# A change to a kernel

A Trainium2 kernel in raw Bass. Each change is traced through the code before it is run; then its result is given, and at the end why.

## The inputs

From the reference program:

~~~python
kernel_name = 'mk_audio_tower_d1_tok_audfeat256_r4_9af0e5'
~~~

The reference program's inputs, by name, type and shape:

~~~text
x: float32 [128, 125, 64]
L0_tok_w: float32 [5, 1, 64]
L0_tok_b: float32 [64]
L0_tok_gamma: float32 [64]
L0_tok_beta: float32 [64]
L0_tok_alpha: float32 [64]
L0_attn_A_log: float32 [16]
L0_attn_D_param: float32 [64]
L0_attn_scale: float32 [64]
L0_attn_W_dt: float32 [64, 64]
L0_attn_b_dt: float32 [64]
L0_attn_W_B: float32 [16, 64]
L0_attn_b_B: float32 [16]
L0_attn_W_C: float32 [16, 64]
L0_attn_b_C: float32 [16]
L0_ffn_Wr: float32 [64, 64]
L0_ffn_br: float32 [64]
L0_ffn_W1: float32 [64, 64, 128]
L0_ffn_b1: float32 [64, 128]
L0_ffn_W2: float32 [64, 128, 64]
L0_ffn_b2: float32 [64, 64]
~~~

## The kernel

This version passes the check below. Parts that the changes do not touch are left out, as marked.

~~~python
from contextlib import ExitStack
import concourse.bass as bass
from concourse import mybir
F32 = mybir.dt.float32
I32 = mybir.dt.int32
U32 = mybir.dt.uint32
U8 = mybir.dt.uint8
BF16 = mybir.dt.bfloat16
ALU = mybir.AluOpType
ACT = mybir.ActivationFunctionType
ET = mybir.EngineType
AX_X = mybir.AxisListType.X
P = 128
T_IN = 125
C = 64
TAPS = 5
L = 63
GL = 7
# ... lines 19 to 31 left out
S = L + 1
DC = 16
NDC = C // DC
U = DC * S
BANK = 512
E = 64
HID = 128
TOK = P * L
ROW = 68
SHARES = ((0, 16), (16, 40), (40, L))
UNIT = 4
UNITS = [-(-(z - a + E // 2) // UNIT) for a, z in SHARES]
PAIRS = [UNIT * n for n in UNITS]
UROWS = 2 * UNIT * P
QG = 8
NQ = -(-L // QG)
QP = 2
OUTS = [(a, min(a + 8, 56)) for a in range(0, 56, 8)] + [(56, 60), (60, L)]
PARTS = ((0, 8), (8, 16), (16, 24), (24, 40), (40, L))
QN = 3
EPS_GN = 0.001
EPS_LN = 1e-05
DT_MIN = 1e-19
DT_RESTART = 1e18
# ... lines 56 to 70 stand in the diff
LAG = 16
EVERY = 2
# ... lines 73 to 79 stand in the diff
    return [i < z for z in bounds[1:]].index(True)
def pairs_of(i):
    h = share_at(STEP0, i)
    d = i - STEP0[h]
    return range(PAIR0[h] + 2 * d, PAIR0[h] + min(2 * d + 2, PAIRS[h]))
def in_share(n):
    return n - PAIR0[share_at(PAIR0, n)]
def step_of(n):
    return STEP0[share_at(PAIR0, n)] + in_share(n) // 2
def eight(g):
    return slice(PL * g, min(PL * (g + 1), L))
def span_of(g):
    return slice(QG * g, min(QG * (g + 1), L))
def part_of(g):
    return [QG * g < z for a, z in PARTS].index(True)
# ... lines 95 to 100 stand in the diff
    return UNIT0[share_at(PAIR0, n)] + in_share(n) // UNIT
class Chain:
    def __init__(self, eng, sem, at=0):
        self.eng, self.sem, self.at = eng, sem, at
    def link(self, ins):
        ins.then_inc(self.sem, 1)
        self.at = self.at + 1
        self.eng.wait_ge(self.sem, self.at)
def build(nc, x, w, b, gamma, beta, alpha, A_log, D_param, scale, W_dt, b_dt, W_B, b_B, W_C, b_C,
          Wr, br, W1, b1, W2, b2, out):
    sorted_rows, expert_out = ([nc.dram_tensor(f"{name}{k}", (UNITS[k] * UROWS, C), F32, kind="Internal").ap()
                                for k in range(len(SHARES))] for name in ("sorted_rows", "expert_out"))
    packed = nc.dram_tensor("packed", (E, P, WROW), F32, kind="Internal").ap()
    with ExitStack() as ctx:
        def sb(name, shape, dt=F32):
            return ctx.enter_context(nc.sbuf_tensor(name, shape, dt))
        def sem(name):
            return ctx.enter_context(nc.semaphore(name))
        XPAIRS = L + 2
        x_w1 = sb("x_w1", [P, XPAIRS * P])
        hg = sb("hg", [P, L, C])
# ... lines 122 to 128 left out
        ident = sb("ident", [P, P])
# ... lines 130 to 145 left out
        pad_rows = sb("pad_rows", [P, 2 * UNIT * C])
# ... lines 147 to 165 left out
        b2w = sb("b2w", [P, P])
# ... lines 167 to 172 left out
        wtap = hh_ring[:, 4, BANK:BANK + TAPS * C].rearrange("p (k d) -> p k d", d=C)
        ctmp = hh_ring[:, 4, 0:GL * C].rearrange("p (l d) -> p l d", d=C)
        gtmp = hh_flat[:, 0:2 * SL * C].rearrange("p (k l d) -> p k l d", k=2, d=C)
        h_gamma = xt[:, 0:L * C].rearrange("p (l d) -> p l d", d=C)
        xn_flat = xp1[:, :, :].rearrange("p l r -> p (l r)")
        xn = xn_flat[:, 0:(L + 1) * C].rearrange("p (l d) -> p l d", d=C)
        uP = x_w1[:, 0:PUT * PL // 2 * P].rearrange("p (k n) -> p k n", k=PUT)
        w_flat = w_ring[:, :, :].rearrange("p k n -> p (k n)")
        tmp = xt[:, 0:C * S]
        tmp3 = tmp.rearrange("p (d s) -> p d s", s=S)
        dt3 = dt.rearrange("p (d s) -> p d s", s=S)
        one_hot = hh_flat[:, 0:L * E].bitcast(BF16).rearrange("p (c l e) -> p c l e", c=2, e=E)
        picked = w_flat[:, 0:2 * QG * E]
        row_i = w_flat[:, 2 * QG * E:2 * QG * E + 8 * L].bitcast(I32).rearrange("p (k c l) -> p k c l", k=4, c=2)
        nT = xt[:, 0:3 * BANK].rearrange("p (k n) -> p k n", k=3)
        comb = [v.rearrange("p (l e) -> p l e", e=E) for v in (us_lg[:, 0:(L + 1) * E], hh_flat[:, 0:(L + 1) * E])]
        cT = w_flat[:, 0:2 * BANK].rearrange("p (k n) -> p k n", k=2)
        o = XRING * 2 * WROW
        w_places = [v[:, 2 * WROW * k:2 * WROW * (k + 1)].rearrange("p (t n) -> p t n", t=2)
                    for v, count in ((x_w1, XRING), (dt_t, 10), (bc[:, :, :].rearrange("p n s -> p (n s)"), 5))
                    for k in range(count)]
# ... lines 194 to 204 stand in the diff
        def banks(a, n):
            return ps[:, a:a + n, :].rearrange("p k n -> p (k n)")
        s_x = [sem(f"s_x{g}") for g in range(NG)]
        s_settled = sem("s_settled")
        s_xready = sem("s_xready")
        s_vecs = sem("s_vecs")
        s_wcol = sem("s_wcol")
        s_wproj = sem("s_wproj")
        s_moew = sem("s_moew")
        s_pack = sem("s_pack")
        s_padw = sem("s_padw")
        s_zero = sem("s_zero")
        s_pool = sem("s_pool")
        s_ident = sem("s_ident")
        s_consts = sem("s_consts")
        s_wconv = sem("s_wconv")
        s_xT = sem("s_xT")
        s_xTc = sem("s_xTc")
# ... lines 223 to 275 left out
        s_ln2 = sem("s_ln2")
        s_squares = sem("s_squares")
        s_hot = sem("s_hot")
        s_cnt = sem("s_cnt")
        s_cntc = sem("s_cntc")
        s_rank = sem("s_rank")
        s_pick = sem("s_pick")
        s_tot = sem("s_tot")
        s_te = sem("s_te")
        s_off = sem("s_off")
        s_teT = sem("s_teT")
        s_tei = sem("s_tei")
        s_slot = sem("s_slot")
        s_disp = [sem(f"s_disp{k}") for k in range(len(SHARES))]
        s_rows = [sem(f"s_rows{k}") for k in range(RING)]
        s_win = [sem(f"s_win{k}") for k in range(WRING)]
        s_pstep = sem("s_pstep")
        s_astep = sem("s_astep")
# ... lines 294 to 304 stand in the diff
        def h_buf(k, n=1):
            return hh_ring[:, k % 4:k % 4 + n, :].rearrange("p k (d s) -> p k d s", s=S)[:, :, :, 1:S]
        def hc_buf(k, n=1):
            return hc_ring[:, k % 4:k % 4 + n, :].rearrange("p k (d s) -> p k d s", s=S)[:, :, :, 1:S]
        def w_buf(k, n=1):
# ... lines 310 to 315 stand in the diff
            h = share_at(UNIT0, n)
            u = n - UNIT0[h]
            eng.dma_start(rows_in[:, n % RING].rearrange("p q n -> p (q n)"),
                          sorted_rows[h][u * UROWS:(u + 1) * UROWS, :].rearrange("(p t) r -> p (t r)", t=2 * UNIT)
                          ).then_inc(s_rows[n % RING], 16)
        def first_block(i):
            a = GL * (i + NGQ) + (i > 0)
            return a, GL * (i + NGQ + 1) + 1 - a
        def settle(eng):
            eng.sem_inc(s_settled, 1)
        def experts(engine, g):
            return nc.values_load_multi_w_load_instructions(te[0:1, bass.ds(g, IDS)], engines=[engine],
                                                            min_val=0, max_val=(E - 1) * BLOCK,
                                                            skip_runtime_bounds_check_because="te is a count of experts, "
                                                            "clamped to E - 1, times the bytes of a block")[1]
        block = ctx.enter_context(nc.Block())
        @block.sync
        def _(sp):
# ... lines 334 to 336 left out
            for g in range(NG):
                a, z = cut[g] * C, cut[g + 1] * C
                sp.dma_start(x_w1[:, P + a:P + z], flat[:, a:z]).then_inc(s_x[g], 16)
# ... lines 340 to 344 left out
            for g in range(NG):
                sp.wait_ge(s_x[g], 16)
                sp.sem_inc(s_xready, 1)
            sp.wait_ge(s_pool, 5)
            for k in range(len(SHARES)):
                sp.dma_start(sorted_rows[k].rearrange("(p j t) r -> p j (t r)", p=P, t=2 * UNIT),
                             pad_rows[:, :].unsqueeze(1).broadcast_to([P, UNITS[k], 2 * UNIT * C])
# ... lines 352 to 361 left out
            for t in range(2):
                sp.dma_start(b2w[t * C:(t + 1) * C, t * C:(t + 1) * C], b2).then_inc(s_b2, 16)
            blocks = packed.rearrange("e p n -> (e p n)").bitcast(U8)
            def load_weights(h, q, es):
                n = PAIR0[h] + q
                if n >= WRING:
                    sp.wait_ge(s_dstep, dve_rounds(step_of(n - WRING) + 1))
# ... lines 369 to 381 left out
            for g, (a, z) in enumerate(OUTS):
                sp.wait_ge(s_fin, g + 1)
                sp.dma_start(out[:, a:z, :], hg[:, a:z, :]).then_inc(s_out, 16)
            sp.wait_ge(s_out, 16 * len(OUTS))
        @block.gpsimd
        def _(pool):
            ch = Chain(pool, s_pool)
            ch.link(pool.memset(ident[:, :], 0.0))
            ch.link(pool.memset(ident2[:, :], 0.0))
            pool.affine_select(out=ident[:, :], in_=ident[:, :], compare_op=ALU.not_equal, fill=1.0, base=0,
# ... lines 392 to 403 left out
            blocks = x_w1[:, :].rearrange("p (m h d) -> p m h d", h=2, d=C)
            def conv_here(g):
                a = GL * g
                y = hg[:, a:a + GL, :]
                for k in range(TAPS):
# ... lines 409 to 412 left out
                    if k > 0:
                        ch.link(pool.tensor_tensor(y, y, ctmp, ALU.add))
                pool.wait_ge(s_vecs, 16 * 6)
                pool.tensor_tensor(y, y, vecs[:, 0:1, :].broadcast_to([P, GL, C]), ALU.add).then_inc(s_yq, 1)
            def by_gamma(g):
                span = slice(GL * g, GL * (g + 1))
# ... lines 419 to 422 left out
                pool.tensor_tensor(h_gamma[:, span, :], hg[:, span, :], vecs[:, 1:2, :].broadcast_to([P, GL, C]), ALU.mult
# ... lines 424 to 431 left out
            def rest(n):
                m = slab(n)
                pool.wait_ge(s_neg, n + 1)
                pool.tensor_tensor(hg[:, m, :], hg[:, m, :], gtmp[:, n % 2, 0:m.stop - m.start, :], ALU.add
                                   ).then_inc(s_hn, 1)
            def normalise(g):
# ... lines 438 to 440 left out
                ch.link(pool.tensor_tensor(xn[:, m, :], hg[:, m, :], scale, ALU.mult))
                pool.tensor_tensor(xn[:, m, :], xn[:, m, :], shift, ALU.add).then_inc(s_lnq, 1)
# ... lines 443 to 467 left out
            def inverse_times_u(c):
                span = slice(c * U, (c + 1) * U)
                pool.wait_ge(s_newton, c)
                pool.tensor_tensor(up[:, span], tmp[:, span], us_lg[:, span], ALU.mult).then_inc(s_up, 1)
# ... lines 472 to 495 left out
            pool.wait_ge(s_us, NSL)
            for c in range(1, NDC):
                inverse_times_u(c)
            with pool.Fori(0, NDC - 1) as c:
                chunk(c, False)
            chunk(NDC - 1, True)
            def normalise2(g):
                m = slice(span_of(g).stop - QN, span_of(g).stop)
                scale, shift = (lsm[:, i, m].unsqueeze(2).broadcast_to([P, QN, C]) for i in (5, 6))
                pool.wait_ge(s_nmr, part_of(g) + 1)
                ch.link(pool.tensor_tensor(xn[:, m, :], hg[:, m, :], scale, ALU.mult))
                pool.tensor_tensor(xn[:, m, :], xn[:, m, :], shift, ALU.add).then_inc(s_ln2q, 1)
            for g in range(QP):
                normalise2(g)
            pool.wait_ge(s_padw, 16 * len(SHARES))
            def keep_pace(d):
                if d in GROUP_AT:
                    pool.wait_ge(s_hot, GROUP_AT[d])
                if d in OFFSETS_AT:
# ... lines 515 to 522 stand in the diff
                        keep_pace(2 * span_of(g).start + c * (span_of(g).stop - span_of(g).start) + l - span_of(g).start)
                        pool.indirect_dma_start(
                            out=sorted_rows[h], out_offset=bass.IndirectOffsetOnAxis(ap=slot_i[:, c, l:l + 1], axis=0),
                            in_=xn[:, l, :], in_offset=None).then_inc(s_disp[h], 16)
            for g in groups_of(0):
                pool.wait_ge(s_slot, g + 1)
                send(0, g)
            for h in range(1, len(SHARES)):
                pool.wait_ge(s_slot, len(groups_of(0)) + h)
                for g in groups_of(h):
                    send(h, g)
            for h in range(len(SHARES)):
                for j in range(YRING):
                    pool.wait_ge(s_st[j], 16 * ((STEP0[h + 1] + YRING - 1 - j) // YRING))
                for g, (a, z) in enumerate(OUTS):
                    if not SHARES[h][0] <= a < SHARES[h][1]:
                        continue
                    for c, y in enumerate((y1, y2)):
                        for l in range(a, z):
# ... lines 542 to 547 left out
        def _(pe):
            def x_transposes(i):
# ... lines 550 to 552 left out
                for j in range(n):
                    last = pe.transpose(t[:, j * P:(j + 1) * P], x_w1[:, (a + j) * P:(a + j + 1) * P], ident[:, :])
# ... lines 555 to 580 left out
            pe.transpose(ps[:, 0, 0:NPROJ], wst[:, :], ident[0:NPROJ, 0:NPROJ]).then_inc(s_wT, 1)
# ... lines 582 to 593 left out
            for g in range(NPL):
# ... lines 595 to 598 left out
                for j in range(PL // 2):
                    a = (PL * g + 2 * j) * C
                    last = pe.transpose(ps[:, g % 2, j * P:(j + 1) * P], xn_flat[:, a:a + P], ident[:, :])
# ... lines 602 to 606 left out
            def ssm_sums(c, last):
                pe.wait_ge(s_h2, c + H2_CR)
                half = DC // 2
                for k in range(-1, N - 1 if last else N):
# ... lines 611 to 615 left out
                    for i in range(2):
                        ins = pe.matmul(ps[:, i, :], ident[:, :], src[:, i * BANK:(i + 1) * BANK],
                                        start=(k < 0), stop=(k == (N - 2 if last else N - 1)), skip_group_check=True)
                    ins.then_inc(s_add, 1)
                    if k < 0:
                        for i in range(2):
                            pe.matmul(ps[:, i, :].rearrange("p (d s) -> p d s", s=S)[:, :, 1:S], ident[:, :],
                                      hg[:, :, bass.ds(c * DC + i * half, half)].rearrange("p l d -> p d l"),
# ... lines 624 to 641 left out
            def transposes_of(g):
                pe.wait_ge(s_ln2, g + 1)
                pe.wait_ge(s_ln2q, min(g + 1, QP))
                for j in range(QG // 2):
                    l = QG * g + 2 * j
                    last = pe.transpose(ps[:, 0, j * P:(j + 1) * P], xn[:, l:l + 2, :].rearrange("p l d -> p (l d)"),
                                        ident[:, :])
# ... lines 649 to 705 left out
            def tiles_of(h):
                pe.wait_ge(s_te, h + 1)
                pe.transpose(ps[0:1, 3, 2 * E:2 * E + P], tile_e[:, h:h + 1], ident[:, :]).then_inc(s_teT, 1)
# ... lines 709 to 720 left out
                        logits_of(g + 2)
                totals_of(h)
                counts_of(h, gs[-1])
                for g in gs[:-1]:
                    offsets_of(h, g)
                ranks_of(h, gs[-1])
                offsets_of(h, gs[-1])
                if h + 1 < len(SHARES):
                    for g in (gs[-1] + 1, gs[-1] + 2):
                        transposes_of(g)
                        logits_of(g)
                        if g == gs[-1] + 1:
                            tiles_of(h)
                else:
                    tiles_of(h)
            pe.wait_ge(s_tei, len(SHARES))
            def rows_T(i):
                for j, n in enumerate(pairs_of(i)):
# ... lines 739 to 745 stand in the diff
                for n in pairs_of(i):
# ... lines 747 to 762 stand in the diff
                if k >= LATE:
                    pe.wait_ge(s_dstep, k - 2 * LAG_H + 1)
                    last = outputs(k - LATE)
                if LAG_H <= k < STEP0[-1] + LAG_H:
# ... lines 767 to 794 stand in the diff
            act.dma_start(wcol[0:C, 1:2], w[2, 0, :].rearrange("(c a) -> c a", a=1)).then_inc(s_wcol, 16)
            act.dma_start(wcol[C:P, 2:3], w[1, 0, :].rearrange("(c a) -> c a", a=1)).then_inc(s_wcol, 16)
            act.dma_start(wcol[0:C, 2:3], w[0, 0, :].rearrange("(c a) -> c a", a=1)).then_inc(s_wcol, 16)
            act.dma_start(wtap.rearrange("p k d -> p (k d)"), w.rearrange("k a c -> a (k c)").broadcast_to([P, TAPS * C])
                          ).then_inc(s_wtap, 16)
            for i, v in enumerate((b, gamma, beta, alpha, D_param, scale)):
                act.dma_start(vecs[:, i, :], v.rearrange("(a c) -> a c", a=1).broadcast_to([P, C])
                              ).then_inc(s_vecs, 16)
            for i, (v, a) in enumerate(((b_dt, 0), (b_B, C), (b_C, C + N))):
                act.dma_start(b_proj[:, a:a + (C, N, N)[i]], v.rearrange("(a c) -> a c", a=1).broadcast_to([P, (C, N, N)[i]])
                              ).then_inc(s_bproj, 16)
            act.dma_start(a_log[:, :], A_log.rearrange("(a c) -> a c", a=1).broadcast_to([P, N])
                          ).then_inc(s_aexp, 16)
            act.preload_act_table_set("sqrt_and_others")
            for i in range(NGP):
                a, n = first_block(i)
                act.wait_ge(s_xT, i + 1)
                act.activation(xt[:, a * P:(a + n) * P], banks(2 * (i % 3), 2)[:, 0:n * P], ACT.Copy).then_inc(s_xTc, 1)
            act.wait_ge(s_wT, 1)
            act.wait_ge(s_zero, 5)
            for v in range(2):
                half = slice(v * C, (v + 1) * C)
                act.activation(wcat[half, v * NPROJ:(v + 1) * NPROJ], ps[half, 0, 0:NPROJ], ACT.Copy).then_inc(s_wcat, 1)
# ... lines 818 to 823 left out
            def normalise(g):
                act.wait_ge(s_nm, PL * g // SL + 1)
                for l in range(PL * g, eight(g).stop - PN):
                    last = act.activation(xn[:, l, :], hg[:, l, :], ACT.Identity, scale=lsm[:, 5, l:l + 1],
                                          bias=lsm[:, 6, l:l + 1])
                last.then_inc(s_ln, 1)
            def uP_copy(g):
# ... lines 831 to 833 left out
                act.activation(uP[:, g % PUT, :], ps[:, g % 2, :], ACT.Copy).then_inc(s_uTc, 1)
# ... lines 835 to 873 left out
            def sum_out(c):
                act.wait_ge(s_add, (c + 1) * (N + 1) + ADD_CR)
                settle(act)
                act.activation(hg[:, :, bass.ds(c * DC, DC)].rearrange("p l d -> p d l"),
                               banks(0, 2).rearrange("p (d s) -> p d s", s=S)[:, :, 1:S], ACT.Copy
                               ).then_inc(s_h2, 1)
            def skip(c, j):
                d = c * DC + j
                act.activation(hh_ring[:, 4, j * S:(j + 1) * S], us3[:, d, :], ACT.Copy, scale=vecs[:, 4, d:d + 1]
# ... lines 883 to 912 left out
            def std(c):
                span = slice(*PARTS[c])
                act.wait_ge(s_stat, c + 1)
                act.activation(lsm[:, 4, span], lsm[:, 3, span], ACT.Sqrt, scale=1.0 / C, bias=eps[:, 1:2]
                               ).then_inc(s_std, 1)
            def norm(g):
                act.wait_ge(s_nmr, part_of(g) + 1)
                for l in range(QG * g, span_of(g).stop - (QN if g < QP else 0)):
                    last = act.activation(xn[:, l, :], hg[:, l, :], ACT.Identity, scale=lsm[:, 5, l:l + 1],
                                          bias=lsm[:, 6, l:l + 1])
                last.then_inc(s_ln2, 1)
            def nT_copy(g):
# ... lines 925 to 927 left out
                act.activation(nT[:, g % 3, :], ps[:, 0, :], ACT.Copy).then_inc(s_uTc, 1)
            def logits_copy(g):
                n = span_of(g).stop - QG * g
                act.wait_ge(s_lg, g + 1)
                act.activation(logits[:, span_of(g), :], ps[:, 2, 0:n * E].rearrange("p (l e) -> p l e", e=E),
                               ACT.Copy).then_inc(s_lgc, 1)
            def counts_copy(g, n):
                act.wait_ge(s_cnt, g + 1)
                act.activation(counts[:, g % 2, 0:n * E], ps[:, 3, 0:n * E], ACT.Copy).then_inc(s_cntc, 1)
# ... lines 937 to 948 left out
                for g in gs[:-1]:
                    if g + 2 <= gs[-1]:
                        norm(g + 2)
                    counts_copy(g, 2)
                    if g + 2 <= gs[-1]:
                        nT_copy(g + 2)
                        logits_copy(g + 2)
                counts_copy(gs[-1], 1)
                if h + 1 < len(SHARES):
                    std(3 + h)
                    if h > 0:
                        norm(gs[-1] + 1)
                    nT_copy(gs[-1] + 1)
                    logits_copy(gs[-1] + 1)
                    norm(gs[-1] + 2)
                    nT_copy(gs[-1] + 2)
                    logits_copy(gs[-1] + 2)
            act.wait_ge(s_ediff, 1)
# ... lines 967 to 976 stand in the diff
                q, m = in_share(pairs_of(i)[0]), len(pairs_of(i))
                act.wait_ge(s_dstep, dve_rounds(i + 1))
                rows = expert_out[share_at(STEP0, i)].rearrange("(u p t) d -> u p t d", p=P, t=2 * UNIT)
                act.dma_start(rows[q // UNIT, :, 2 * (q % UNIT):2 * (q % UNIT) + 2 * m, :],
                              y_e[:, i % YRING, 0:m].rearrange("p q t d -> p (q t) d")).then_inc(s_st[i % YRING], 16)
            def rows_of_unit(u):
                if u in UNIT0:
                    h = UNIT0.index(u)
                    act.wait_ge(s_disp[h], 16 * 2 * (SHARES[h][1] - SHARES[h][0]))
                load_rows(act, u)
            def next_rows(i):
                d = i + 1
                u = d // (UNIT // 2) - 1 + RING
                if d % (UNIT // 2) == 0 and u < UNIT0[-1]:
                    rows_of_unit(u)
            for v in range(RING):
                rows_of_unit(v)
            for k in range(STEP0[-1] + LAG_H):
                act.wait_ge(s_pstep, k + 1)
                if k < STEP0[-1]:
# ... lines 997 to 1002 stand in the diff
                if k > LATE:
# ... lines 1004 to 1014 stand in the diff
            dve.memset(x_w1[:, 0:P], 0.0).then_inc(s_zero, 1)
            dve.memset(xt[:, 0:P], 0.0).then_inc(s_zero, 1)
            dve.memset(xt[:, (L + 1) * P:(L + 2) * P], 0.0).then_inc(s_zero, 1)
            dve.memset(x_w1[:, P + T_IN * C:(L + 2) * P], 0.0).then_inc(s_zero, 1)
            dve.memset(wcat[:, :], 0.0).then_inc(s_zero, 1)
            dve.memset(wr[:, :], 0.0).then_inc(s_zero, 1)
            dve.memset(b2w[:, :], 0.0).then_inc(s_zero, 1)
            for s, n in ((s_h, H_CR), (s_hcp, HCP_CR), (s_g, G_CR), (s_h2, H2_CR),
                         (s_add, ADD_CR)):
                dve.sem_inc(s, n)
            dve.memset(wcol[C:P, 0:1], 0.0).then_inc(s_dve, 1)
            dve.memset(eps[:, 0:1], EPS_GN).then_inc(s_dve, 1)
            dve.memset(eps[:, 1:2], EPS_LN).then_inc(s_dve, 1)
            dve.memset(eps[:, 2:3], 1.0).then_inc(s_dve, 1)
            dve.memset(dt.rearrange("p (d s) -> p d s", s=S)[:, :, 0:1], DT_RESTART).then_inc(s_dve, 1)
            dve.memset(bc[:, :, 0:1], 0.0).then_inc(s_dve, 1)
            ch.at = 6
            ch.link(dve.memset(xn[:, L, :], 0.0))
            ch.link(dve.memset(w_flat.rearrange("p (k s) -> p k s", s=S)[:, :, 0:1], 0.0))
# ... lines 1034 to 1039 left out
            for g in (2, 3, 4, 0, 5, 6, 7, 1, 8):
                if g == 7:
                    dve.wait_ge(s_xTc, 5)
                    dve.tensor_copy(ps[:, 2, 2 * C:3 * C], vecs[:, 2, :]).then_inc(s_dve, 1)
                    dve.tensor_scalar(ps[:, 2, C:2 * C], vecs[:, 3, :], -1.0, None, ALU.add).then_inc(s_dve, 1)
                y = hg[:, GL * g:GL * (g + 1), :]
                if g >= NGQ:
                    i = g - NGQ
                    dve.wait_ge(s_conv, i + 1)
                    dve.tensor_tensor(y, ps[:, 6 + i % 2, 0:GL * C].rearrange("p (l d) -> p l d", d=C),
                                      vecs[:, 0:1, :].broadcast_to([P, GL, C]), ALU.add).then_inc(s_y, 1)
# ... lines 1051 to 1065 left out
            def group_norm(n):
                m, w = slab(n), slab(n).stop - slab(n).start
                h, t = hg[:, m, :], gtmp[:, n % 2, 0:w, :]
# ... lines 1069 to 1075 left out
            def statistics(n):
                m = slab(n)
                dve.wait_ge(s_hn, n + 1)
                for l in range(m.start, m.stop):
                    dve.bn_stats(lstat[:, l, :], hg[:, l, :]).then_inc(s_dve, 1)
# ... lines 1081 to 1083 left out
                dve.tensor_tensor(both[:, m, :], lstat[:, m, 1:3], odd[:, m, :], ALU.add).then_inc(s_dve, 1)
# ... lines 1085 to 1090 left out
                dve.tensor_tensor(lsm[:, 3, m], lsm[:, 1, m], both[:, m, 1], ALU.add).then_inc(s_var, 1)
# ... lines 1092 to 1097 left out
            def projected(g):
# ... lines 1099 to 1101 left out
                for i, (k0, k1, w) in enumerate(cuts):
                    a = 1 + PL * g + 4 * k0
                    span = slice(a, a + (k1 - k0) * w)
                    bias = b_proj[:, :].unsqueeze(2).unsqueeze(3).broadcast_to([P, NPROJ, k1 - k0, w])
                    dve.tensor_tensor(dt3[:, :, span].rearrange("p n (k m) -> p n k m", m=w), t[:, 0:C, k0:k1, 0:w],
                                      bias[:, 0:C], ALU.add).then_inc(s_dve, 1)
                    ch.at = ch.at + 1
                    last = dve.tensor_tensor(bc[:, :, span].rearrange("p n (k m) -> p n k m", m=w), t[:, C:NPROJ, k0:k1, 0:w],
                                             bias[:, C:NPROJ], ALU.add)
# ... lines 1111 to 1144 left out
            def delta(c):
                d = parts[c][1]
                dve.wait_ge(s_lnp, c + 1)
                dve.scalar_tensor_tensor(out=d, in0=d, scalar=DT_MIN, in1=banks(6 - 2 * c, 2), op0=ALU.max, op1=ALU.add
                                         ).then_inc(s_dt, 1)
            def newton(c):
# ... lines 1151 to 1155 left out
                if c == 0:
                    ch.link(dve.scalar_tensor_tensor(out=r, in0=t, scalar=-2.0, in1=r, op0=ALU.add, op1=ALU.mult))
                    dve.tensor_tensor(v, r, u, ALU.mult).then_inc(s_up, 1)
                else:
                    dve.scalar_tensor_tensor(out=t, in0=t, scalar=-2.0, in1=r, op0=ALU.add, op1=ALU.mult
# ... lines 1161 to 1177 left out
            def ssm_chunk(c, last):
                for k in range(N):
# ... lines 1180 to 1184 left out
                    dve.scalar_tensor_tensor(out=wv, in0=body(dA), scalar=1.0, in1=wv, op0=ALU.add, op1=ALU.mult
# ... lines 1186 to 1190 left out
                    dve.tensor_tensor_scan(hh_ring[:, k % 4, :], dA, w_ring[:, k % 4, :], 0.0, ALU.mult, ALU.add
# ... lines 1192 to 1200 left out
            def sum_of(c):
                a, z = PARTS[c]
                dve.tensor_tensor(hg[:, a:z, (NDC - 1) * DC:C].rearrange("p l d -> p d l"),
                                  banks(0, 2).rearrange("p (d s) -> p d s", s=S)[:, :, 1 + a:1 + z],
                                  body(hc_ring[:, (N - 1) % 4, :])[:, :, a:z], ALU.add).then_inc(s_h2, 1)
# ... lines 1206 to 1208 left out
            def positions_of(c):
                a, z = PARTS[c]
                dve.wait_ge(s_h2, NDC - 1 + c + 1 + H2_CR)
                for l in range(a, z):
                    last = dve.bn_stats(lstat[:, l, :], hg[:, l, :])
                last.then_inc(s_dve, 1)
                ch.at = ch.at + 1
            def variance_of(c):
                dve.wait_ge(s_dve, ch.at)
                span = slice(*PARTS[c])
                even, odd = lstat[:, span, 1], lstat[:, span, 4]
                dve.tensor_tensor(lsm[:, 0, span], even, odd, ALU.add)
                dve.tensor_tensor(lsm[:, 2, span], lstat[:, span, 2], lstat[:, span, 5], ALU.add)
                ch.link(dve.tensor_tensor(lsm[:, 1, span], even, odd, ALU.subtract))
                ch.link(dve.scalar_tensor_tensor(out=lsm[:, 1, span], in0=lsm[:, 1, span], scalar=C / 4.0,
                                                 in1=lsm[:, 1, span], op0=ALU.mult, op1=ALU.mult))
                dve.tensor_tensor(lsm[:, 3, span], lsm[:, 1, span], lsm[:, 2, span], ALU.add).then_inc(s_stat, 1)
            def scales_of(c):
                span = slice(*PARTS[c])
                dve.wait_ge(s_std, c + 1)
                ch.link(dve.reciprocal(lsm[:, 5, span], lsm[:, 4, span]))
                dve.scalar_tensor_tensor(out=lsm[:, 6, span], in0=lsm[:, 0, span], scalar=-0.5, in1=lsm[:, 5, span],
# ... lines 1231 to 1234 left out
            for k, v in enumerate((ident, tri, ones)):
# ... lines 1236 to 1238 left out
            dve.sem_inc(s_squares, 1)
# ... lines 1240 to 1266 left out
            def offsets_of(h):
                dve.wait_ge(s_tot, h + 1)
                ch.link(dve.tensor_scalar(small_i[:, :], ps[:, 2, 0:E], float(P - 1), None, ALU.add))
# ... lines 1270 to 1272 left out
                ch.link(dve.tensor_tensor_scan(ends, tiles, zero, 0.0, ALU.add, ALU.add))
                dve.tensor_tensor(first_tile[:, :], ends, tiles, ALU.subtract).then_inc(s_off, 1)
            def slots_of(g):
# ... lines 1276 to 1285 left out
                ch.link(dve.tensor_reduce(top[:, 6:8, v], m, AX_X, ALU.add))
            def rows_of(a, z):
                i = row_i[:, :, :, a:z]
                ch.link(dve.tensor_copy(i[:, 0], top[:, 6:8, a:z]))
                dve.tensor_scalar(i[:, 1], i[:, 0], 7, 2 * UNIT - 1, ALU.logical_shift_right, ALU.bitwise_and)
# ... lines 1291 to 1294 left out
            def tiles_of(h):
                ch.link(dve.tensor_scalar(under, ends, tile_no[:, 0:1], None, ALU.is_le))
                dve.tensor_reduce(tile_e[:, h:h + 1], under, AX_X, ALU.add).then_inc(s_te, 1)
# ... lines 1298 to 1314 left out
            stats_of(4)
            offsets_of(1)
            scales_of(4)
            for g in groups_of(1):
                slots_of(g)
            rows_of(*SHARES[1])
            tiles_of(1)
            for g in groups_of(2):
                choose(g)
            dve.tensor_tensor(top[:, 0, :], mx[:, :, 1], mx[:, :, 0], ALU.subtract).then_inc(s_ediff, 1)
            offsets_of(2)
            for g in groups_of(2):
                slots_of(g)
            rows_of(*SHARES[2])
            tiles_of(2)
            dve.wait_ge(s_eexp, 1)
            ch.link(dve.tensor_scalar(top[:, 4, :], top[:, 1, :], 1.0, None, ALU.add))
            ch.link(dve.reciprocal(top[:, 5, :], top[:, 4, :]))
# ... lines 1333 to 1339 stand in the diff
                m = len(pairs_of(i))
# ... lines 1341 to 1347 stand in the diff
                    last = dve.tensor_scalar(comb[k][:, l, :], iota_e[:, :], top[:, 2 + k, l:l + 1], gates[k][:, l:l + 1],
                                             ALU.is_equal, ALU.mult)
                if l % 8 == 7 or l + 1 == L:
                    last.then_inc(s_dve, 1)
                    ch.at = ch.at + 1
# ... lines 1353 to 1368 stand in the diff
                    both_gates(i // 8 - 1)
                if i < L:
                    gates_at(i)
            def gate_rows(k, g):
                span, n = slice(*OUTS[g]), OUTS[g][1] - OUTS[g][0]
                y = (y1, y2)[k]
                dve.wait_ge(s_yl[k][g], 16 * n)
# ... lines 1376 to 1387 stand in the diff
_INS = ["x", "L0_tok_w", "L0_tok_b", "L0_tok_gamma", "L0_tok_beta", "L0_tok_alpha", "L0_attn_A_log",
        "L0_attn_D_param", "L0_attn_scale", "L0_attn_W_dt", "L0_attn_b_dt", "L0_attn_W_B", "L0_attn_b_B",
        "L0_attn_W_C", "L0_attn_b_C", "L0_ffn_Wr", "L0_ffn_br", "L0_ffn_W1", "L0_ffn_b1", "L0_ffn_W2",
        "L0_ffn_b2"]
def kernel(**inputs):
    import numpy as _np
    import concourse.bacc as _bacc
    from concourse import mybir as _mybir
    from concourse.bass_utils import run_bass_kernel_spmd as _run
    nc = _bacc.Bacc("TRN2", target_bir_lowering=False, num_devices=1)
    arrays, args = {}, []
    for name in _INS:
        a = _np.ascontiguousarray(inputs[name])
        arrays[f"in_{name}"] = a
        args.append(nc.dram_tensor(f"in_{name}", a.shape, _mybir.dt.from_np(a.dtype), kind="ExternalInput").ap())
    args.append(nc.dram_tensor("out_dram", (P, L, C), F32, kind="ExternalOutput").ap())
    build(nc, *args)
    r = _run(nc, [arrays], core_ids=[0])
    return r.results[0]["out_dram"]
~~~

## The check

Each version is built for the chip and then run in the instruction-level simulator with its race detector on. The run must end, and the outputs must be finite and agree with the reference within bounds. A version can fail by a data race, a semaphore race, a deadlock, NaN or inf, wrong values, a read of memory that it has not written, or a refusal by the build. The simulator fills memory that was never written with NaN and refuses most reads of bytes that still belong to an earlier tile.

## Change 1, to the kernel above

~~~diff
--- before.py
+++ after.py
@@ -56,15 +56,17 @@
 NPROJ = C + 2 * N
 H_CR, HCP_CR, ADD_CR, G_CR, H2_CR = 4, 4, 2, 1, 1
 RING = 4
-XRING = 8
+XRING = 10
 WRING = XRING + 15
 YRING = 4
-LAG_H, LATE = 2, 4
+DEPTH = 3
+LAG_H, LATE = DEPTH, 2 * DEPTH
+TURNED, ADDED = 16, 20
 STEPS = [-(-n // 2) for n in PAIRS]
 PAIR0, UNIT0, STEP0 = ([sum(v[:h]) for h in range(len(SHARES) + 1)] for v in (PAIRS, UNITS, STEPS))
 WROW = HID + C + 1
 BLOCK = 4 * P * WROW
-OUT = 2 * C
+OUT = C
 CQ = -(-L // 8)
 IDS = 32
 FIRST_STEP = 44
@@ -73,7 +75,6 @@
 GROUP_AT = {6: 3, 12: 4, 20: 5, 40: 6, 44: 7, 48: 8}
 OFFSETS_AT = {26: 2, 52: 3}
 STEP_AT = {d: (d - FIRST_STEP - LAG) * STEP0[-1] // 153 for d in range(FIRST_STEP + LAG + EVERY, FIRST_STEP + LAG + 154, EVERY)}
-BIAS_AT = {212 + 3 * q: q + 1 for q in range(CQ)}
 def slab(n):
     return slice(SL * n, min(SL * (n + 1), L))
 def share_at(bounds, i):
@@ -95,6 +96,8 @@
 def groups_of(h):
     a, z = SHARES[h]
     return range(a // QG, -(-z // QG))
+def group_at(k, first):
+    return (k - first) // 8 if k >= first and (k - first) % 8 == 0 and (k - first) // 8 < CQ else None
 def dve_rounds(steps):
     return steps + LATE - LAG_H
 def unit_of(n):
@@ -194,11 +197,11 @@
         hc_ring = x_w1[:, o:o + 4 * U].rearrange("p (k n) -> p k n", k=4)
         rows_in = x_w1[:, o:o + RING * UNIT * P].rearrange("p (k q n) -> p k q n", k=RING, n=P)
         o += RING * UNIT * P
-        xT_e = x_w1[:, o:o + 4 * P].rearrange("p (k q n) -> p k q n", k=2, n=P)
-        o += 4 * P
-        hT_e = x_w1[:, o:o + 8 * P].rearrange("p (k t q n) -> p k t q n", k=2, t=2, n=P)
-        o += 8 * P
+        xT_e = x_w1[:, o:o + 2 * DEPTH * P].rearrange("p (k q n) -> p k q n", k=DEPTH, n=P)
+        o += 2 * DEPTH * P
         y_e = x_w1[:, o:o + YRING * 4 * C].rearrange("p (k q t d) -> p k q t d", k=YRING, q=2, d=C)
+        o = 3 * BANK
+        hT_e = w_flat[:, o:o + 4 * DEPTH * P].rearrange("p (k t q n) -> p k t q n", k=DEPTH, t=2, n=P)
         y1 = xt[:, 0:L * C].rearrange("p (l d) -> p l d", d=C)
         y2 = xt[:, L * C:2 * L * C].rearrange("p (l d) -> p l d", d=C)
         ps = ctx.enter_context(nc.psum_tensor("ps", [P, 8, BANK], F32))
@@ -294,11 +297,6 @@
         s_dstep = sem("s_dstep")
         s_st = [sem(f"s_st{k}") for k in range(YRING)]
         s_yl = [[sem(f"s_yl{k}_{g}") for g in range(len(OUTS))] for k in range(2)]
-        s_comb = sem("s_comb")
-        s_cT = sem("s_cT")
-        s_cTc = sem("s_cTc")
-        s_cb = sem("s_cb")
-        s_cbc = sem("s_cbc")
         s_b2 = sem("s_b2")
         s_fin = sem("s_fin")
         s_out = sem("s_out")
@@ -310,6 +308,14 @@
             return w_ring[:, k % 4:k % 4 + n, :].rearrange("p k (d s) -> p k d s", s=S)[:, :, :, 1:S]
         def vec_of(k, n=1):
             return bc[:, k:k + n, 1:S].unsqueeze(2).broadcast_to([P, n, DC, L])
+        def bank_of(k):
+            return ps[:, k % DEPTH, :], ps[:, DEPTH + k % DEPTH, :]
+        def rows_home(i, j, n=1):
+            return bank_of(i)[0][:, j * P:(j + n) * P]
+        def hidden_home(i, t, j):
+            return bank_of(i + LAG_H)[t][:, (2 * (1 - t) + j) * P:(2 * (1 - t) + j + 1) * P]
+        def outputs_home(i, a, z):
+            return bank_of(i + LATE)[1][:, 2 * P + a * OUT:2 * P + z * OUT]
         def w_of(n):
             return w_places[n % WRING]
         def load_rows(eng, n):
@@ -515,8 +521,6 @@
                     pool.wait_ge(s_off, OFFSETS_AT[d])
                 if d in STEP_AT:
                     pool.wait_ge(s_pstep, STEP_AT[d] + LATE)
-                if d in BIAS_AT:
-                    pool.wait_ge(s_cbc, BIAS_AT[d])
             def send(h, g):
                 for c in range(2):
                     for l in range(span_of(g).start, span_of(g).stop):
@@ -739,7 +743,7 @@
                     u = unit_of(n)
                     if in_share(n) % UNIT == 0:
                         pe.wait_ge(s_rows[u % RING], 16 * (u // RING + 1))
-                    last = pe.transpose(ps[:, i % 2, j * P:(j + 1) * P], rows_in[:, u % RING, in_share(n) % UNIT, :],
+                    last = pe.transpose(rows_home(i, j), rows_in[:, u % RING, in_share(n) % UNIT, :],
                                         ident[:, :])
                 return last
             def hidden(i):
@@ -747,16 +751,27 @@
                     pe.wait_ge(s_win[n % WRING], 32 * (n // WRING + 1))
                 for j, n in enumerate(pairs_of(i)):
                     for t in range(2):
-                        last = pe.matmul(ps[:, 2 + 2 * (i % 2) + t, j * P:(j + 1) * P],
+                        last = pe.matmul(hidden_home(i, t, j),
                                          w_of(n)[t * C:(t + 1) * C, t, 0:HID],
-                                         xT_e[t * C:(t + 1) * C, i % 2, j, :], start=True, stop=True)
+                                         xT_e[t * C:(t + 1) * C, i % DEPTH, j, :], start=True, stop=True)
                 return last
             def outputs(i):
                 for j, n in enumerate(pairs_of(i)):
                     for t in range(2):
-                        last = pe.matmul(ps[:, 6 + i % 2, (2 * j + t) * OUT:(2 * j + t + 1) * OUT], hT_e[:, i % 2, t, j, :],
+                        last = pe.matmul(outputs_home(i, 2 * j + t, 2 * j + t + 1), hT_e[:, i % DEPTH, t, j, :],
                                          w_of(n)[:, t, HID + C - OUT:HID + C], start=True, stop=True)
                 return last
+            def gates_T(q):
+                for j in range(4):
+                    last = pe.transpose(ps[:, 6, j * P:(j + 1) * P],
+                                        comb[0][:, 8 * q + 2 * j:8 * q + 2 * j + 2, :].rearrange("p l e -> p (l e)"), ident[:, :])
+                return last
+            def bias_of(q):
+                for j in range(4):
+                    last = pe.matmul(ps[:, 7, j * P:(j + 1) * P], cT[:, q % 2, j * P:(j + 1) * P], b2w[:, :],
+                                     start=True, stop=True)
+                return last
+            pe.wait_ge(s_b2, 32)
             for k in range(STEP0[-1] + LATE):
                 if k >= LAG_H:
                     pe.wait_ge(s_astep, k - LAG_H + 1)
@@ -767,28 +782,11 @@
                     last = hidden(k - LAG_H)
                 if k < STEP0[-1]:
                     last = rows_T(k)
+                if group_at(k, TURNED) is not None:
+                    last = gates_T(group_at(k, TURNED))
+                if group_at(k, ADDED) is not None:
+                    last = bias_of(group_at(k, ADDED))
                 last.then_inc(s_pstep, 1)
-            pe.wait_ge(s_b2, 32)
-            pe.wait_ge(s_dstep, dve_rounds(STEP0[-1]))
-            def bias_of(q):
-                pe.wait_ge(s_cTc, q + 1)
-                if q >= 2:
-                    pe.wait_ge(s_cbc, q - 1)
-                for j in range(4):
-                    last = pe.matmul(ps[:, 4 + q % 2, j * P:(j + 1) * P], cT[:, q % 2, j * P:(j + 1) * P], b2w[:, :],
-                                     start=True, stop=True)
-                last.then_inc(s_cb, 1)
-            for q in range(CQ):
-                pe.wait_ge(s_comb, q + 1)
-                if q >= 2:
-                    pe.wait_ge(s_cTc, q - 1)
-                for j in range(4):
-                    last = pe.transpose(ps[:, q % 2, j * P:(j + 1) * P],
-                                        comb[0][:, 8 * q + 2 * j:8 * q + 2 * j + 2, :].rearrange("p l e -> p (l e)"), ident[:, :])
-                last.then_inc(s_cT, 1)
-                if q > 0:
-                    bias_of(q - 1)
-            bias_of(CQ - 1)
         @block.scalar
         def _(act):
             act.dma_start(wcol[C:P, 1:2], w[3, 0, :].rearrange("(c a) -> c a", a=1)).then_inc(s_wcol, 16)
@@ -967,10 +965,10 @@
             act.activation(top[:, 1, :], top[:, 0, :], ACT.Exp).then_inc(s_eexp, 1)
             def xT_copy(i):
                 m = len(pairs_of(i))
-                return act.activation(xT_e[:, i % 2, 0:m, :].rearrange("p q n -> p (q n)"), ps[:, i % 2, 0:m * P], ACT.Copy)
+                return act.activation(xT_e[:, i % DEPTH, 0:m, :].rearrange("p q n -> p (q n)"), rows_home(i, 0, m), ACT.Copy)
             def relu_A(i):
                 for j, n in enumerate(pairs_of(i)):
-                    last = act.activation(hT_e[:, i % 2, 0, j, :], ps[:, 2 + 2 * (i % 2), j * P:(j + 1) * P], ACT.Relu,
+                    last = act.activation(hT_e[:, i % DEPTH, 0, j, :], hidden_home(i, 0, j), ACT.Relu,
                                           bias=w_of(n)[:, 0, HID + C:WROW])
                 return last
             def store(i):
@@ -997,6 +995,9 @@
                     last = xT_copy(k)
                 if k >= LAG_H:
                     last = relu_A(k - LAG_H)
+                if group_at(k, TURNED) is not None:
+                    q = group_at(k, TURNED)
+                    last = act.activation(cT[:, q % 2, :], ps[:, 6, :], ACT.Copy)
                 last.then_inc(s_astep, 1)
                 if k < STEP0[-1]:
                     next_rows(k)
@@ -1004,11 +1005,6 @@
                     store(k - LATE - 1)
             for i in range(STEP0[-1] + LAG_H - LATE - 1, STEP0[-1]):
                 store(i)
-            for q in range(CQ):
-                act.wait_ge(s_cT, q + 1)
-                if q >= 2:
-                    act.wait_ge(s_cb, q - 1)
-                act.activation(cT[:, q % 2, :], ps[:, q % 2, :], ACT.Copy).then_inc(s_cTc, 1)
         @block.vector
         def _(dve):
             ch = Chain(dve, s_dve)
@@ -1333,7 +1329,7 @@
             ch.link(dve.tensor_tensor(gate2[:, :], top[:, 1, :], top[:, 5, :], ALU.mult))
             def relu_B(i):
                 for j, n in enumerate(pairs_of(i)):
-                    last = dve.tensor_scalar(hT_e[:, i % 2, 1, j, :], ps[:, 3 + 2 * (i % 2), j * P:(j + 1) * P],
+                    last = dve.tensor_scalar(hT_e[:, i % DEPTH, 1, j, :], hidden_home(i, 1, j),
                                              w_of(n)[:, 1, HID + C:WROW], 0.0, ALU.add, ALU.max)
                 return last
             def y_copy(i):
@@ -1341,7 +1337,7 @@
                 if i >= YRING:
                     dve.wait_ge(s_st[i % YRING], 16 * (i // YRING))
                 return dve.tensor_copy(y_e[:, i % YRING, 0:m].rearrange("p q t d -> p (q t) d"),
-                                       ps[:, 6 + i % 2, 0:2 * m * OUT].rearrange("p (q d) -> p q d", d=OUT)[:, :, OUT - C:OUT])
+                                       outputs_home(i, 0, 2 * m).rearrange("p (q d) -> p q d", d=OUT)[:, :, OUT - C:OUT])
             gates = (top[:, 5, :], gate2[:, :])
             def gates_at(l):
                 for k in range(2):
@@ -1353,16 +1349,21 @@
             def both_gates(q):
                 span = slice(8 * q, 8 * (q + 1))
                 dve.wait_ge(s_dve, ch.at)
-                dve.tensor_tensor(comb[0][:, span, :], comb[0][:, span, :], comb[1][:, span, :], ALU.add
-                                  ).then_inc(s_comb, 1)
+                dve.tensor_tensor(comb[0][:, span, :], comb[0][:, span, :], comb[1][:, span, :], ALU.add)
             for k in range(2):
                 ch.link(dve.memset(comb[k][:, L, :], 0.0))
+            def add_bias(q):
+                n = min(8, L - 8 * q)
+                h = hg[:, 8 * q:8 * q + n, :]
+                return dve.tensor_tensor(h, ps[:, 7, 0:n * C].rearrange("p (l d) -> p l d", d=C), h, ALU.add)
             for k in range(LAG_H, STEP0[-1] + LATE):
                 dve.wait_ge(s_pstep, k + 1)
                 if k < STEP0[-1] + LAG_H:
                     last = relu_B(k - LAG_H)
                 if k >= LATE:
                     last = y_copy(k - LATE)
+                if group_at(k, ADDED) is not None:
+                    last = add_bias(group_at(k, ADDED))
                 last.then_inc(s_dstep, 1)
                 i = k - LAG_H
                 if i > 0 and i % 8 == 0 and i // 8 <= CQ:
@@ -1376,12 +1377,6 @@
                 ch.link(dve.tensor_tensor(y[:, span, :], y[:, span, :],
                                           gates[k][:, span].unsqueeze(2).broadcast_to([P, n, C]), ALU.mult))
                 return dve.tensor_tensor(hg[:, span, :], hg[:, span, :], y[:, span, :], ALU.add)
-            for q in range(CQ):
-                n = min(8, L - 8 * q)
-                h = hg[:, 8 * q:8 * q + n, :]
-                dve.wait_ge(s_cb, q + 1)
-                ch.link(dve.tensor_tensor(h, ps[:, 4 + q % 2, 0:n * C].rearrange("p (l d) -> p l d", d=C), h, ALU.add))
-                dve.sem_inc(s_cbc, 1)
             for g in range(len(OUTS)):
                 ch.link(gate_rows(0, g))
                 gate_rows(1, g).then_inc(s_fin, 1)
~~~

### Trace

Step 1. The hunks in order.
- Constants: XRING 8→10 (so WRING 25), DEPTH 3, LAG_H 3, LATE 6, TURNED 16, ADDED 20, OUT 128→64. `BIAS_AT` goes and `group_at` arrives.
- Views: `xT_e` three deep in `x_w1`; `hT_e` three deep, moved to `w_flat` from 3*BANK; `hc_ring`, `rows_in` and `y_e` shift with `o`.
- Semaphores `s_comb`, `s_cT`, `s_cTc`, `s_cb`, `s_cbc` go.
- New PSUM homes: `bank_of`, `rows_home`, `hidden_home`, `outputs_home`.
- Pool: the `s_cbc` wait goes.
- PE: `gates_T` (bank 6) and `bias_of` (bank 7) move into the step loop, with the `s_b2` wait ahead of it.
- ACT: the `cT` copy moves into its rounds.
- DVE: `add_bias` moves into its rounds, and `both_gates` loses its increment.

Step 2. Sizes. UNITS = 12, 14, 14; PAIRS = 48, 56, 56; STEP0 = 0, 24, 52, 80; every step has two pairs. `x_w1` has 65*128 = 8320 columns. Weights take 10*386 = 3860, `rows_in` runs to 5908, `xT_e` (768) to 6676, `y_e` (1024) to 7700. `hc_ring` runs 3860 to 7956. All fit. `hc_ring` pad columns still fall on initialised data: the two memsets and the x load cover 0 to 8320. `hT_e` is 4*3*128 = 1536 columns, at 1536 to 3072. `row_i` ends at 1024+504 = 1528, so there is no overlap. The declaration of `w_ring` is left out, but `w_buf` indexes four slots of U = 1024, hence 4096 columns.

Step 3. Could `hT_e` or `cT` overwrite live scratch? `cT` (0 to 1024) lies on `picked`. The last DVE use of `picked` is in `slots_of`, ahead of `tiles_of(2)`, which raises `s_te`; PE then passes `pe.wait_ge(s_tei, len(SHARES))` before the loop. ACT's first write of either view follows an `s_pstep` increment of that loop, so the scratch is dead. A direct use of these columns in left-out lines cannot be seen.

Step 4. PSUM in round k. PE writes bank k%3 (rows_T in columns 0-255, hidden t=0 in 256-511) and bank 3+k%3 (hidden t=1 in 0-255, outputs in 256-511). `hidden_home(i, t, j)` uses `bank_of(i + LAG_H)` and `outputs_home` uses `bank_of(i + LATE)`, so each reader finds the bank its own round wrote. ACT touches only banks 0-2 and 6; DVE only 3-5 and 7. The two therefore never meet in a bank.

Does PE overwrite early? At k it waits `s_astep >= k-2`, which closes ACT rounds 0..k-3. DVE round j brings `s_dstep` to j-2, and `pe.wait_ge(s_dstep, k - 2 * LAG_H + 1)` is k-5, so round k-3 is done. At k=6: dstep 1, round 3. At k=40: 35, round 37. At k=85: 80, round 82, and `s_astep` 83 of 83. For k=3..5 banks 3-5 have no reader in the loop yet.

Step 5. Row tiles. `hidden` contracts 64 rows at partitions 0 or 64, and the Trainium skill's PSUM page warns that different row tiles must not write one bank at once. t=0 goes to bank k%3 and t=1 to 3+k%3, so alternate matmuls hit different banks. `outputs` and `rows_T` use all 128 rows and share row groups with both. Each group is one matmul with `start=True, stop=True`, so clearing a bank's written-bits loses no partial sum.

Step 6. Ring slots. hidden(k-3) reads `xT_e[(k-3)%3]`, written in ACT round k-3: covered. xT_copy(k) rewrites that slot after `s_pstep` k+1, which follows hidden(k-3). outputs(k-6) reads `hT_e[(k-6)%3]`, written by relu_A and relu_B in round k-3, both covered; the next writers of the slot act in round k, after the PE increment. The TensorE page states that matmuls complete in program order, so the increment on `last` covers all of them.

Step 7. Stores and weights. `dve_rounds(i+1)` = i+4, and y_copy(i) sits in DVE round i+6, count i+4: it agrees. ACT rounds 7..82 issue stores 0..75; the tail range(76, 80) issues the rest, the last needing 83, and DVE rounds 3..85 give 83. A weight slot for pair n waits for y_copy of `step_of(n - WRING)`, after the last relu and output on it. First-fill waits for places 8 and 9 are partly in left-out lines; those columns no longer belong to `hc_ring`.

Step 8. Could pacing deadlock? Share 1's sends (d ≤ 79) need at most 9+6 = 15 PE rounds; ACT first blocks on `s_disp[1]` after round 17 (d=18, u=12). Share 2's sends reach 33+6 = 39; ACT blocks on `s_disp[2]` after round 45. The largest, d=212, needs 79+6 = 85 of 86. y_copy(i) in round i+6 waits for store i-4, issued after ACT round i+3, which itself needs DVE round i+2. No cycle. The early `s_b2` wait is fed by DMAs that SP issues ahead of the weights.

Step 9. Is `comb` ready for `gates_T(q)` with no semaphore of its own? both_gates(q) runs where k-3 = 8(q+1), DVE round 8q+11. PE round 8q+16 waits dstep 8q+11, round 8q+13, whose increment is on later instructions of the FIFO engine. q=0: rounds 11 and 16. q=7: rounds 67 and 72, after gates_at(62) in round 65; row 63 is zeroed by the memset. Inside both_gates, `dve.wait_ge(s_dve, ch.at)` covers its inputs.

Step 10. Bank 6 is written at round 16+8q and copied by ACT in the same round after `s_pstep`; the next write eight rounds on waits for that copy. bias_of(q) at 20+8q waits astep 18+8q, and the copy is count 17+8q. `cT` slot q%2 is rewritten at 32+8q, after a PE round past the matmuls. Bank 7 follows the same pattern with DVE; add_bias is the `last` that raises `s_dstep`.

Step 11. `hg` is now changed while steps run. Its earlier readers, `norm`, `normalise2` and `positions_of` among them, precede the loop; dispatch reads `xn`. The removed `ch.link` raises a same-engine hazard: may gate_rows read `hg` stale? The last add_bias is round 76, count 74; PE round 79 waits 74, and DVE round 79 waits on that PE round. gate_rows comes after round 85, so a semaphore path orders it. `add_bias` has one PSUM input and a legal SBUF output; q=7 takes n=7, 448 columns.

Step 12. OUT = 64 makes the rhs columns 128-191, exactly W2, and y_copy slices 0:64. No removed semaphore keeps a visible waiter.

Step 13. No fault was found. The riskiest new access is the PE read of `comb[0]` in `gates_T`, closed by `pe.wait_ge(s_dstep, k - 2 * LAG_H + 1)`, two rounds beyond the writer. What remains uncertain is left-out use of `w_flat` and the first-fill weight waits. The forecast is a pass.

Verdict before the run: it passes the check (chance of passing: 88 in 100).

### Result

The version passed the check. It also gave the right result on a Trainium2 chip.

## Why change 1 passed

A near version failed with a data race:

~~~text
PsumBankConflict: PSUM bank conflict (core 0): Activation READ(ps) and the earlier PE WRITE(ps) both use PSUM bank 0, partitions 0-31, and nothing orders them: the earlier instruction is PE instruction #711 and engine Activation is only synchronized with PE instructions through #709.
Prior Instruction I-3365 :  PE Matmult out=[dt.float32@ps_set+384:[[4096, 128], [1, 128]]] in=[dt.float32@ident_set:[[128, 128], [1, 128]], dt.float32@x_w1_set+4244:[[8320, 128], [1, 128]]] start_tensor_calc=True stop_tensor_calc=True is_transpose=True tile_size=(128, 128) tile_position=(0, 0)  update:S[s_pstep]++1
[cut]
~~~

From that version to this one (the hunks that bear on the fault; 12 others are left out):

~~~diff
--- before.py
+++ after.py
@@ -312,11 +309,12 @@
         def vec_of(k, n=1):
             return bc[:, k:k + n, 1:S].unsqueeze(2).broadcast_to([P, n, DC, L])
+        def bank_of(k):
+            return ps[:, k % DEPTH, :], ps[:, DEPTH + k % DEPTH, :]
         def rows_home(i, j, n=1):
-            a = i % DEPTH % 2 * 2 * P + j * P
-            return ps[:, i % DEPTH // 2, a:a + n * P]
+            return bank_of(i)[0][:, j * P:(j + n) * P]
         def hidden_home(i, t, j):
-            return ps[:, 2 + i % DEPTH, (2 * t + j) * P:(2 * t + j + 1) * P]
+            return bank_of(i + LAG_H)[t][:, (2 * (1 - t) + j) * P:(2 * (1 - t) + j + 1) * P]
         def outputs_home(i, a, z):
-            return ps[:, 2 + DEPTH + i % DEPTH, a * OUT:z * OUT]
+            return bank_of(i + LATE)[1][:, 2 * P + a * OUT:2 * P + z * OUT]
         def w_of(n):
             return w_places[n % WRING]
~~~

The easiest place to break is a PSUM bank that PE refills while ACT or DVE still reads it. In round k PE waits for `s_astep` k-2 and, from round 6, `s_dstep` k-5. ACT and DVE rounds through k-3 are then done, and rounds k-2 and k-1 may still run.

`return ps[:, k % DEPTH, :], ps[:, DEPTH + k % DEPTH, :]` keeps this right: rounds k, k-1 and k-2 have different banks. ACT takes its step data from banks 0-2 and DVE from 3-5, so these two do not meet either. `gates_T` and `bias_of` have banks 6 and 7.

The near version had `return ps[:, i % DEPTH // 2, a:a + n * P]`, which puts steps with i % 3 = 0 and 1 in the two halves of bank 0. The message names a PE write at `ps_set+384` (i % 3 = 1, j = 1) from `x_w1_set+4244`, pair 3 of unit slot 0. It is likely PE instruction #711 of `rows_T(1)`, against ACT's `xT_copy(0)`; the ACT instruction is cut off. PE round 1 has no ACT wait.

The rule is in the PSUM page and the message: unordered engines may not share a bank and quadrant, even at different columns. The kernel before the change used `ps[:, i % 2, ...]` for rows, with PE one round ahead at most.

The trace in hindsight. Step 4 decided it: it matched each round's bank to the rounds that PE's waits leave open, and that is what the near version got wrong. One clause there is false: "For k=3..5 banks 3-5 have no reader in the loop yet". DVE round 3 reads bank 3 in `relu_B(0)` and may still run while PE is in rounds 4 and 5. Those rounds write banks 4 and 5, so the conclusion stands. Step 13 ranked `comb[0]` riskiest, while the near run broke on banks. The pass settles, for the simulator, the doubts about `w_flat` scratch and first-fill weight waits in steps 2, 3 and 7, which rested on left-out lines; the chip gave the right result too.

To carry over. When a software pipeline over PSUM is deepened, list the rounds that the waits leave unfinished on each reading engine and check that the round being written shares no whole bank with them; separate columns of one bank do not help.
